# A change to a kernel

A Trainium2 kernel in raw Bass for eight cores. Each change is traced through the code before it is run; then its result is given, and at the end why.

## The inputs

From the reference program:

~~~python
kernel_name = 'mk_conv_preact_d1_conv_nchw192_9b1ea6'
_drawn_inputs = setup_inputs
def setup_inputs(seed: int = 0):
    np.random.seed(seed)
    _w = jnp.asarray
    def _rec_inputs():
        import jax
        import jax.numpy as jnp
        _gk = jax.random.key(seed)
        x = -0.0002221 + 1 * jax.random.normal(jax.random.fold_in(_gk, 1), (2, 192, 256, 256), jnp.float32)
        return x
    x = _rec_inputs()
    def _L0_conv_setup():
        import jax, jax.numpy as jnp
        import numpy as np
        DIM = 192
        HEADS = 8
        EPS = 1e-12
        def _l2norm(t):
            n = jnp.sqrt(jnp.sum(t * t, axis=-1, keepdims=True))
            return t / jnp.maximum(n, EPS)
        key = jax.random.key(seed)
        k1, k2, k3, k4 = jax.random.split(key, 4)
        b, c, h, w = (2, DIM, 256, 256)
        x = jax.random.normal(k1, (b, c, h, w), dtype=jnp.float32)
        qkv_w = jax.random.normal(k2, (3 * c, c), dtype=jnp.float32) * (1.0 / np.sqrt(c))
        dw_w = jax.random.normal(k3, (3 * c, 1, 3, 3), dtype=jnp.float32) * (1.0 / 3.0)
        proj_w = jax.random.normal(k4, (c, c), dtype=jnp.float32) * (1.0 / np.sqrt(c))
        temperature = jnp.ones((HEADS, 1, 1), dtype=jnp.float32)
        return {'x': x, 'qkv_w': qkv_w, 'dw_w': dw_w, 'proj_w': proj_w, 'temperature': temperature}
    _L0_conv_all = _L0_conv_setup()
    _L0_conv_in = {k: v for k, v in _L0_conv_all.items() if k in ('qkv_w', 'dw_w', 'proj_w', 'temperature', )}
    del _L0_conv_all
    return {
        "x": x,
        "L0_conv_qkv_w": _L0_conv_in["qkv_w"],
        "L0_conv_dw_w": _L0_conv_in["dw_w"],
        "L0_conv_proj_w": _L0_conv_in["proj_w"],
        "L0_conv_temperature": _L0_conv_in["temperature"],
    }
def setup_inputs(seed=0):
    import zlib
    import numpy as np
    out = dict(_drawn_inputs(seed))
    spreads = {'L0_conv_temperature': (1.0, 0.2)}
    factors = {}
    for name, (base, spread) in spreads.items():
        noise = np.random.default_rng([zlib.crc32(name.encode()), seed]).standard_normal(out[name].shape)
        drawn = base * np.exp(spread * noise) if base else spread * noise
        out[name] = jnp.asarray(drawn.astype(out[name].dtype))
    for name, factor in factors.items():
        out[name] = (out[name] * factor).astype(out[name].dtype)
    return out
~~~

## The kernel

This version passes the check below. Parts that the changes do not touch are left out, as marked.

~~~python
from contextlib import ExitStack
import numpy as np
from concourse import mybir
ALU = mybir.AluOpType
ACT = mybir.ActivationFunctionType
F32 = mybir.dt.float32
AX_X = mybir.AxisListType.X
CORES = 8
P = 128
BATCH, C, H, W = 2, 192, 256, 256
HEADS, HC = 8, 24
CHUNKS = 8
ROWS1 = H // CHUNKS
ROW_GROUPS, CHUNK_GROUPS = 2, 2
ROWS2 = ROWS1 // ROW_GROUPS
OWN = CHUNKS // CHUNK_GROUPS
REST = C - P
SETS1, SETS2 = ROWS1 + 2, ROWS2 + 2
PAD = W + 2
LQ, LK = HC * OWN, HC * CHUNKS
GROUP = 32
MAIN_HEADS = P // GROUP
EXTRA = GROUP - HC
OUT_COLS = W + W // 2
LATE_HEADS = [6, 7, 4, 5]
# ... lines 26 to 38 left out
BANK = 512
DMA = 16
TAPS = [(dy, dx) for dy in range(3) for dx in range(3)]
LAST = len(TAPS) - 1
CHUNK_HALVES, ROW_PAIRS = "own chunks, others", "even rows, odd rows"
TILES = {"k0": (8, C, None), "q0": (4, 0, None), "k_rest": (4, C + P, CHUNK_HALVES), "q_rest": (4, P, ROW_PAIRS),
         "v0": (8, 2 * C, None), "v_rest": (4, 2 * C + P, CHUNK_HALVES)}
NAMES = list(TILES)
SLOTS = {name: n for name, (n, _, _) in TILES.items()}
STAGE1, STAGE2 = NAMES[:4], NAMES[4:]
FIRST_SLOT = {name: sum(SLOTS[m] for m in NAMES[:i]) for i, name in enumerate(NAMES)}
ALL_SLOTS = sum(SLOTS.values())
QK_SLOTS = sum(SLOTS[m] for m in STAGE1)
USED_BY = {"k0": "v0", "q0": "v_rest"}
RING_OF = {v: k for k, v in USED_BY.items()} | {m: m for m in STAGE1}
DVE_TILES = ["k0", "q0", "k_rest"]
PRODUCTS = {m: 3 if m == "k0" else 2 for m in DVE_TILES + STAGE2}
def products(m, r):
# ... lines 57 to 64 stand in the diff
    return sum(products(m, i) - 1 for i in range(r) if products(m, i)) + n
U_RING = {"k0": 4, "q0": 4, "k_rest": 4, "q_rest": 2}
def u_schedule():
    def fills(g):
        tiles = STAGE2 if g >= SETS1 else ["q_rest"] + DVE_TILES if g % 2 else DVE_TILES
# ... lines 70 to 78 left out
def small_fill_schedule():
    order = []
    for r in range(ROWS1):
        order += [(m, r, j) for m in ("k0", "q0") for j in range(SLOTS[m] // 2)]
        if r % 2 == 0:
            order += [("q_rest", r, j) for j in range(2)]
        order += [("k_rest", r, j) for j in range(2)]
        if r == 1:
            order += [("bias", 0, 0)]
# ... lines 88 to 105 stand in the diff
                     edge_mask_in, out):
    first_fills1, step_fills1, step_fills2 = u_schedule()
    u_order = first_fills1 + sum(step_fills1, []) + sum(step_fills2, [])
    u_index = {f: n for n, f in enumerate(u_order)}
    u_banks = [FIRST_BANKS[n % len(FIRST_BANKS)] if n < len(first_fills1) else n % 2 for n in range(len(u_order))]
    small_index = {f: n for n, f in enumerate(small_fill_schedule())}
    late_index = {f: n for n, f in enumerate(late_schedule())}
    def u_count(g, tile):
        return u_index[g, tile, SLOTS[tile] // 2 - 1] + 1
# ... lines 115 to 120 left out
    with ExitStack() as ctx:
        nc.disable_value_cache = True
        ctx.enter_context(nc.allow_non_contiguous_dma("norms of a few KB are permuted"))
        def sb(name, shape, dt=F32):
            return ctx.enter_context(nc.sbuf_tensor(name, shape, dt))
        def sem(name):
            return ctx.enter_context(nc.semaphore(name))
        w_main, w_rest = sb("w_main", [P, 3 * C]), sb("w_rest", [P, 3 * C])
        taps = sb("taps", [P, len(TILES), 9])
# ... lines 130 to 151 left out
        result = sb("result", [P, 2, OWN, OUT_COLS])
# ... lines 153 to 166 left out
        def conv_of(m, r):
            if m in STAGE1:
                return conv[m][r % 3]
            return conv[m][(r - 1) % 4] if r else conv[RING_OF[m]][(ROWS1 + r) % 3]
# ... lines 171 to 176 left out
        at = u_mem[:, u_start["q_rest"]:u_start["q_rest"] + 2 * CHUNKS * P].rearrange("p (s n) -> p s n", n=P)
        at_main = at[:, 0:CHUNKS]
        at_half = {"rest": at[:, CHUNKS:CHUNKS + OWN], "extra": at[:, CHUNKS + OWN:]}
        attended = [qk_mem[:, n * HEADS * W:(n + 1) * HEADS * W].rearrange("p (b w) -> p b w", b=4) for n in range(2)]
        proj = u_mem[:, u_start["k_rest"]:u_start["k_rest"] + HEADS * C].rearrange("p (h o) -> p h o", h=HEADS)
        v_extra = [u_mem[:, a:a + OWN * W].rearrange("p (s w) -> p s w", w=W)
                   for a in (u_start["k_rest"] + HEADS * C, u_start["k_rest"] + HEADS * C + OWN * W)]
        psum = ctx.enter_context(nc.psum_tensor("psum", [P, 8, BANK], F32))
# ... lines 185 to 193 stand in the diff
        gn_pe, gn_act, bn_folded = sem("gn_pe"), sem("gn_act"), sem("bn_folded")
        weights_scaled, bias_ready, pads_zeroed, diag_made = sem("weights_scaled"), sem("bias_ready"), sem("pads_zeroed"), sem("diag_made")
        x_loaded = [sem("x_loaded0"), sem("x_loaded1")]
        u_ready, u_evac = sem("u_ready"), sem("u_evac")
        product_made = {m: sem(f"product_made_{m}") for m in PRODUCTS}
        product_added = {m: sem(f"product_added_{m}") for m in PRODUCTS}
        taps_done = {m: sem(f"taps_done_{m}") for m in NAMES}
        small_ready, small_evac = sem("small_ready"), sem("small_evac")
        pair_half, pair_ready, pair_evac = sem("pair_half"), sem("pair_ready"), sem("pair_evac")
        squared = sem("squared")
        scores_done = sem("scores_done")
        sums_ready, roots_ready, norms_ready, norm_step = sem("sums_ready"), sem("roots_ready"), sem("norms_ready"), sem("norm_step")
        norms_stored, scales_loaded = sem("norms_stored"), sem("scales_loaded")
# ... lines 207 to 215 stand in the diff
        squares = [(m, r, part) for r in range(ROWS1) for m in STAGE1 if m != "q_rest" or r % 2 == 0 for part in range(SLOTS[m] // 4)]
        squared_at = {square: n + 1 for n, square in enumerate(squares)}
        def used(engine, m, r):
            engine.wait_ge(small_ready, small_index[m, r, SLOTS[m] // 2 - 1 if m != "q_rest" else 1] + 1)
# ... lines 220 to 222 left out
        def _(sp):
            x_gn = x_img.rearrange("c h w -> (c h) w").rearrange("(p r) w -> p r w", p=P)
            def gn_load(k):
                r, n = GN_PARTS[k]
                sp.dma_start(gn_in[k % GN_RING][:, 0:n * W], x_gn[:, r:r + n, :]).then_inc(gn_loaded[k % GN_RING], DMA)
            def load_set(g):
                if g >= 2:
                    sp.wait_ge(u_ready, set_count(g - 2))
# ... lines 231 to 237 left out
            for tile, source in ((group_avg[:, :], group_avg_in), (group_sel[:, :, :], group_sel_in),
                                 (w_main[:, :], w_qkv_t[0:P, :]), (w_rest[0:REST, :], w_qkv_t[P:C, :]),
                                 (w_rest[REST:P, :], w_qkv_t[P:C, :]), (edge_mask[:, :, :], edge_mask_in)):
                sp.dma_start(tile, source).then_inc(consts_loaded, DMA)
            load_set(0)
            for tile, source in ((taps[:, :, :], taps_in), (ident[:, :], ident_in),
                                 (temp[:, :], temperature.partition_broadcast(LQ))):
                sp.dma_start(tile, source).then_inc(late_consts_loaded, DMA)
            load_set(1)
            def copy_input(r):
                sp.dma_start(out[:, r], x_own[:, r]).then_inc(input_copied, DMA)
            for g in range(2, SETS1 + 4):
                load_set(g)
                if g % 2 and 5 <= g < 5 + 2 * ROWS2:
                    copy_input((g - 5) // 2)
            def load_proj():
                sp.wait_ge(taps_done["k_rest"], tap_count("k_rest", ROWS1 - 1, LAST))
# ... lines 255 to 264 stand in the diff
                sp.wait_ge(taps_done["v0"], tap_count("v0", r, LAST))
# ... lines 266 to 278 stand in the diff
                at = FIRST_SLOT
                sp.dma_start(k_norms[0:P, :], inv[:, at["k0"]:at["k0"] + CHUNKS]).then_inc(norms_stored, DMA)
                for half in range(2):
                    sp.dma_start(k_norms[P:C, OWN * half:OWN * (half + 1)],
                                 inv[REST * half:REST * (half + 1), at["k_rest"]:at["k_rest"] + CHUNKS // 2]).then_inc(norms_stored, DMA)
                sp.dma_start(q_norms[0:P, :], inv[:, at["q0"]:at["q0"] + OWN]).then_inc(norms_stored, DMA)
                for n in range(2):
                    sp.dma_start(q_norms[P:C, 2 * n:2 * n + 2],
                                 inv[REST * n:REST * (n + 1), at["q_rest"]:at["q_rest"] + 2]).then_inc(norms_stored, DMA)
                sp.wait_ge(norms_stored, 6 * DMA)
                sp.dma_start(row_scale[:, :], q_norms.rearrange("(h c) s -> (c s) h", h=HEADS)).then_inc(scales_loaded, DMA)
                sp.wait_ge(pair_ready, ROWS1 // 2)
                sp.dma_start(u_mem[0:LQ, u_start["q_rest"]:u_start["q_rest"] + HEADS * LK],
                             k_norms.rearrange("(o c) s -> o (c s)", o=1).partition_broadcast(LQ)).then_inc(scales_loaded, DMA)
            load_proj()
# ... lines 294 to 307 stand in the diff
                pool.wait_ge(product_made[m], made(m, r, n))
                pool.dma_start(conv_of(m, r), product_of[m], accum_op=ALU.add).then_inc(product_added[m], DMA)
            def add_products(tiles, r):
                for n in range(1, max(PRODUCTS[m] for m in tiles)):
                    for m in tiles:
# ... lines 313 to 322 stand in the diff
            for r in range(ROWS1):
                if r + 2 < ROWS1:
                    add_product("k0", r + 2, 2)
                if r % 2 and 1 < r and r + 2 < ROWS1:
                    add_product("q0", r + 2, 1)
                    add_product("k_rest", r + 2, 1)
                if r + 3 < ROWS1:
                    add_product("k0", r + 3, 1)
                if (r % 2 or r == 0) and r + 3 < ROWS1:
# ... lines 332 to 338 stand in the diff
                    pool.wait_ge(logits_ready, 1)
                    pool.memset(at, 0.0).then_inc(at_zeroed, 1)
# ... lines 341 to 346 stand in the diff
            pe.wait_ge(gn_dve, 1)
            pe.matmul(psum[:, 0, 0:2], group_avg[:, :], gn[:, 0:2], start=True, stop=True).then_inc(gn_pe, 1)
            pe.wait_ge(gn_dve, 2)
            pe.matmul(psum[:, 1, 0:2], group_sel[:, 0, :], gn[:, 4:6], start=True, stop=True)
            pe.matmul(psum[:, 1, 2:4], group_sel[:, 1, :], gn[:, 4:6], start=True, stop=True).then_inc(gn_pe, 1)
            for n in range(WARM_UP):
                pe.matmul(psum[:, 7, 0:W], group_avg[:, :], conv_mem[:, 35, :], start=n == 0, stop=n + 1 == WARM_UP)
            pe.wait_ge(gn_dve, 4)
            pe.wait_ge(weights_scaled, 2)
            def biases(tiles, bank, at=0):
                for i, m in enumerate(tiles, at):
                    n, col, halves = TILES[m]
                    rows, parts = (REST, 2) if halves else (P, 1)
                    for half in range(parts):
                        bias = bank[rows * half:rows * (half + 1), i:i + 1]
                        pe.matmul(bias, w_main[:, col:col + rows], gn_shift[:, 0:1], start=True, stop=False)
                        mm = pe.matmul(bias, w_rest[0:REST, col:col + rows], gn_shift[0:REST, 1:2], start=False, stop=True)
# ... lines 364 to 366 left out
            def first_conv(fills):
                for pair in (fills[n:n + 2] for n in range(0, len(fills), 2)):
                    last = []
                    for g, m, j in pair:
                        f = u_index[g, m, j]
                        if g not in seen:
                            seen.add(g)
                            pe.wait_ge(x_loaded[g % 2], DMA * (g // 2 + 1))
                        before = [n for n in range(f) if u_banks[n] == u_banks[f]]
                        if before:
                            pe.wait_ge(u_evac, before[-1] + 1)
                        n, col, halves = TILES[m]
                        bank = psum[:, u_banks[f], :]
                        s = 4 * (j // 2) + j % 2
                        parts = [(bank, P, s, g)]
                        if halves == CHUNK_HALVES:
                            parts = [(bank[REST * half:REST * (half + 1)], REST, OWN * half + s, g) for half in range(2)]
                        elif halves == ROW_PAIRS:
                            parts = [(bank[REST * half:REST * (half + 1)], REST, s, g - 1 + half) for half in range(2)]
                        for to, width, s, x_set in parts:
                            pe.matmul(to, w_main[:, col:col + width], x_ring[:, x_set % 2, s:s + 3:2, :], start=True, stop=False)
                        last.append((parts, col))
                    for parts, col in last:
                        for to, width, s, x_set in parts:
                            rows, slot = slice(REST * (s % 2), REST * (s % 2 + 1)), CHUNKS + s // 2
                            mm = pe.matmul(to, w_rest[rows, col:col + width], x_ring[rows, x_set % 2, slot:slot + 2, :],
                                           start=False, stop=True)
                        mm.then_inc(u_ready, 1)
# ... lines 395 to 428 left out
            def to_pixels(m, r, fills):
                for j in fills:
# ... lines 431 to 434 left out
                    for a in range(4):
# ... lines 436 to 442 left out
                        mm = pe.transpose(to, conv_of(m, r)[:, s, P * half:P * (half + 1)], ident[:, :])
                    mm.then_inc(small_ready, 1)
            def make_scores(r, heads_of=range(HEADS)):
                if 0 in heads_of:
                    pe.wait_ge(small_evac, max(small_index["k_rest", r, 1], small_index["q_rest", r - r % 2, 1]) + 1)
                for h in heads_of:
                    heads = slice(HC * h, HC * (h + 1))
                    for half in range(2):
                        mm = pe.matmul(psum[0:LQ, 4 + h // 2, LK * (h % 2):LK * (h % 2 + 1)],
# ... lines 452 to 477 left out
            biases(STAGE1[1:], psum[:, 3, :], 1).then_inc(gn_pe, 1)
            first_conv(first_fills1[4:])
            pe.wait_ge(bias_ready, 4)
            for r in range(ROWS1):
                if r:
                    by_pixels(r - 1, step_fills1[r])
                else:
                    first_conv(step_fills1[0])
                if r == 0:
                    for part in range(2):
                        convolve_row_pair(r, part)
                if r == 2:
# ... lines 490 to 496 stand in the diff
                pe.wait_ge(at_zeroed, 2)
                by_slot = logits_mem[0:LQ, :].rearrange("p (n s) -> p s n", s=CHUNKS)
                for j in range(4):
                    bank = late_bank(("attn", 0, j))
                    for i in range(OWN):
                        for g in range(4):
# ... lines 503 to 506 left out
                            mm = pe.matmul(bank[GROUP * g:GROUP * (g + 1), LQ * i:LQ * (i + 1)], by_slot[:, s, HC * h:HC * h + GROUP],
                                           ident[0:LQ, 0:LQ], start=True, stop=True)
                            if i == OWN - 1:
                                mm.then_inc(attn_transposed, 1)
            def attend_main(n):
                v0 = conv_of("v0", n)
                pe.wait_ge(taps_done["v0"], tap_count("v0", n, LAST))
                if n == 0:
                    pe.wait_ge(late_evac, 4)
                for s in range(CHUNKS):
                    for j in range(4):
                        f, rows = ("attended", n, j), slice(GROUP * j, GROUP * j + HC)
                        if s == 0:
                            free_late(f)
                        pe.matmul(late_bank(f)[:, 0:W], at_main[rows, s, :], v0[rows, s, :], start=s == 0, stop=s == CHUNKS - 1)
            def attend_half(n, phase):
                data = {"rest": conv_of("v_rest", n), "extra": v_extra[n % 2]}
                if phase == 0:
                    pe.wait_ge(taps_done["v_rest"], tap_count("v_rest", n, LAST))
                    pe.wait_ge(extra_copied[n % 2], EXTRA_COPIES * DMA * (n // 2 + 1))
                else:
                    pe.wait_ge(half_attended, 4 * (n + 1))
                for s in range(OWN):
                    for j in range(4):
                        part = "rest" if (j < 2) == (phase == 0) else "extra"
                        to = j if phase == 0 else (j + 2) % 4
                        rows = slice(GROUP * j, GROUP * j + HC)
                        mm = pe.matmul(late_bank(("attended", n, to))[:, W:2 * W], at_half[part][rows, s, :], data[part][rows, s, :],
                                       start=phase == 0 and s == 0, stop=phase == 1 and s == OWN - 1)
                        if s == OWN - 1:
                            mm.then_inc(attended_made if phase else half_attended, 1)
            def project(n):
                if n == 0:
                    pe.wait_ge(proj_loaded, DMA)
                order = [(h, j, half) for j in range(4) for half, h in enumerate((j, LATE_HEADS[j]))]
                for i, (h, j, half) in enumerate(order):
                    if half == 0:
                        pe.wait_ge(late_evac, late_index["attended", n, j] + 1)
                    for s in range(OWN):
                        f, rows = ("projected", n, s), slice(GROUP * s, GROUP * s + HC)
                        if i == 0:
                            free_late(f)
                        mm = pe.matmul(late_bank(f)[:, 0:W], proj[rows, h, 0:P], attended[n % 2][rows, j, W * half:W * (half + 1)],
                                       start=i == 0, stop=i == HEADS - 1)
                        if i == HEADS - 1:
# ... lines 552 to 636 stand in the diff
                for g, m, j in fills:
                    if g == SETS1 and j == 0:
                        act.wait_ge(bias_ready, 5)
                    if g == 0 and m == STAGE1[1] and j == 0:
                        act.wait_ge(bias_ready, 4)
                    f, t = u_index[g, m, j], g - first_set(m)
                    place = g % 4 if m != "q_rest" else g // 2 % 2
                    if j == 0 and g >= 4:
                        before = g - 4
                        if m == "q_rest":
                            act.wait_ge(pair_ready, (before - 1) // 2 + 1)
                        else:
                            tile, row, rows = (RING_OF[m], before, ROWS1) if before < SETS1 else (m, before - SETS1, ROWS2)
                            if row >= rows:
                                act.wait_ge(taps_done[tile], tap_count(tile, rows - 1, 5 if row == rows else LAST))
                            else:
                                if products(tile, row):
                                    act.wait_ge(product_made[tile], made(tile, row, products(tile, row) - 1))
                                row, k = (row - 1, 5) if products(tile, row) == 3 else (row, 2)
                                act.wait_ge(taps_done[tile], tap_count(tile, row, k))
                    act.wait_ge(u_ready, f + 1)
                    s0 = 4 * (j // 2) + j % 2
                    rows = u[m][:, place, s0:s0 + 3:2, 1:W + 1]
                    bank = psum[:, u_banks[f], :].rearrange("p (s w) -> p s w", s=2)
                    first = 1 if m == "q_rest" else 0
                    if t in (first, (SETS1 if m in STAGE1 else SETS2) - 1):
                        edge = 0 if t == first else 1
                        for s in range(2):
                            slot = FIRST_SLOT[m] + s0 + 2 * s
                            ins = act.activation(rows[:, s], bank[:, s], ACT.Identity, bias=edge_bias[:, edge, slot:slot + 1])
                    else:
                        i = NAMES.index(m)
                        ins = act.activation(rows, bank, ACT.Identity, bias=u_bias[:, i:i + 1])
                    ins.then_inc(u_evac, 1)
            def take_pixels(m, r, fills):
                for j in fills:
# ... lines 673 to 675 left out
                    if m == "k0":
                        to = k_t[:, j // 2, 0:P, 4 * (j % 2):4 * (j % 2 + 1)]
                    elif m == "k_rest":
                        to = k_t[:, j, P:C, :].rearrange("p c (e s) -> p c e s", e=2)
                    elif m == "q0":
                        to = q_t[:, r % 2, j, 0:P, :]
                    else:
                        to = q_t[:, :, j, P:C, :]
# ... lines 684 to 830 left out
            def take_attended(n):
                act.wait_ge(attended_made, 4 * (n + 1))
                if n >= 2:
                    act.wait_ge(projected, 12 * (n - 1))
                for j in range(4):
                    act.activation(attended[n % 2][:, j, :], late_bank(("attended", n, j)), ACT.Identity).then_inc(late_evac, 1)
            def take_out(n):
                if n >= 2:
                    act.wait_ge(out_stored[n % 2], DMA * (n // 2))
                act.wait_ge(projected, 12 * (n + 1))
                for s in range(OWN):
                    act.activation(result[:, n % 2, s, :], late_bank(("projected", n, s))[:, 0:OUT_COLS], ACT.Identity).then_inc(late_evac, 1)
            def exps():
                act.wait_ge(max_ready, 1)
                for h in range(HEADS):
                    ins = act.activation(logits[:, h, :], logits[:, h, :], ACT.Exp, bias=soft[:, 1, h:h + 1],
                                         accum_out=soft[:, 2, h:h + 1])
                ins.then_inc(exps_ready, 1)
# ... lines 849 to 865 stand in the diff
                if not attended_in(r):
                    take_u(sum(parts[1:], []))
                if r == 1:
# ... lines 869 to 886 stand in the diff
                dve.wait_ge(gn_read, parts)
                dve.bn_aggr(gn[:, 0:2], bn_stats[:, 0:6 * chunks]).then_inc(bn_folded, 1)
                dve.wait_ge(bn_folded, 1)
                dve.memset(bn_stats[:, FOLDED:FOLDED + 1], float(BN * chunks)).then_inc(bn_folded, 1)
                dve.tensor_copy(bn_stats[:, FOLDED + 1:FOLDED + 2], gn[:, 0:1]).then_inc(bn_folded, 1)
                dve.tensor_scalar(bn_stats[:, FOLDED + 2:FOLDED + 3], gn[:, 1:2], float(BN * chunks), None, ALU.mult).then_inc(bn_folded, 1)
            at = 0
            for k, (_, n) in enumerate(GN_PARTS):
                dve.wait_ge(gn_loaded[k % GN_RING], DMA * (k // GN_RING + 1))
# ... lines 896 to 931 left out
            def biases(part, bank):
                dve.wait_ge(gn_pe, 3 + part.start)
                dve.tensor_copy(u_bias[:, part], psum[:, bank, part]).then_inc(bias_ready, 1)
# ... lines 935 to 939 left out
            biases(slice(0, 1), 2)
            dve.wait_ge(late_consts_loaded, LATE_CONSTS * DMA)
            i = NAMES.index("q_rest")
            for half in range(2):
                rows = slice(REST * half, REST * (half + 1))
                ins = dve.tensor_tensor(diag[rows, :, :],
                                        ident[rows, rows].rearrange("p (o m) -> p o m", o=1).to_broadcast([REST, len(TAPS), REST]),
# ... lines 947 to 965 stand in the diff
                if k == products(m, r):
                    if k:
                        dve.wait_ge(product_added[m], DMA * added(m, r, k - 1))
                else:
                    dve.wait_ge(taps_done[m], tap_count(m, r, k - 1))
                if dx == 0 and (dy == 2 or r == 0) or (k == products(m, r) and r == 0):
                    dve.wait_ge(u_evac, u_count(g + dy, m))
                i = NAMES.index(m)
                if k == 0:
                    if m in STAGE2:
                        used(dve, RING_OF[m], ROWS1 - 3)
                    dve.tensor_scalar(acc, u[m][:, (g + dy) % 4, :, dx:dx + W], taps[:, i, k:k + 1], None, ALU.mult).then_inc(
# ... lines 978 to 981 left out
            def first_row(tiles, done=0):
                order = [(m, 3 * dy + dx) for dy in range(3) for m in tiles for dx in range(3)]
# ... lines 984 to 1010 left out
            def make_logits():
                dve.wait_ge(scores_done, ROWS1)
                dve.wait_ge(scales_loaded, 2 * DMA)
                small(dve.tensor_tensor(row_scale[:, :], row_scale[:, :], temp[:, :], ALU.mult), soft_step, 1)
                for h in range(HEADS):
                    ins = dve.scalar_tensor_tensor(logits[:, h, :], psum[0:LQ, 4 + h // 2, LK * (h % 2):LK * (h % 2 + 1)],
                                                   row_scale[:, h:h + 1], k_scale[:, h, :], ALU.mult, ALU.mult)
                small(ins, logits_ready, 1)
                small(dve.tensor_reduce(soft[:, 0], logits[:, :, :], AX_X, ALU.max), soft_step, 2)
                dve.tensor_scalar(soft[:, 1], soft[:, 0], -1.0, None, ALU.mult).then_inc(max_ready, 1)
            def divide():
                dve.wait_ge(exps_ready, 1)
                small(dve.reciprocal(soft[:, 3], soft[:, 2]), soft_step, 3)
                dve.tensor_tensor(logits[:, :, :], logits[:, :, :],
# ... lines 1025 to 1044 stand in the diff
def v_channels():
    main = [list(range(HC * h, HC * (h + 1))) for h in range(HEADS)]
    extra = main[4] + main[5]
    parts = [main[h] + extra[EXTRA * n:EXTRA * (n + 1)] for n, h in enumerate((0, 1, 2, 3, 6, 7))]
    return np.array(sum(parts, []))
def edge_masks(order, row_group):
    mask = np.ones((P, 2, ALL_SLOTS), np.float32)
    for m in NAMES:
        first, last = (True, True) if m in STAGE1 else (row_group == 0, row_group == ROW_GROUPS - 1)
        for half in range(2):
# ... lines 1055 to 1089 left out
        rows = np.stack(chunks, axis=2)
        rest = np.concatenate([rows[P:, :, 0::2], rows[P:, :, 1::2]])
# ... lines 1092 to 1115 left out
    for (b, own, r0), result in zip(places, results):
# ... lines 1117 to 1122 left out
~~~

## The check

Each version is built for the chip and then run in the instruction-level simulator with its race detector on. The run must end, and the outputs must be finite and agree with the reference within bounds. A version can fail by a data race, a semaphore race, a deadlock, NaN or inf, wrong values, a read of memory that it has not written, or a refusal by the build. The simulator fills memory that was never written with NaN and refuses most reads of bytes that still belong to an earlier tile.

## Change 1, to the kernel above

~~~diff
--- before.py
+++ after.py
@@ -57,8 +57,6 @@
     return 0 if r == 0 else min(2, PRODUCTS[m]) if r == 1 else PRODUCTS[m]
 def tap_count(m, r, k):
     return sum(len(TAPS) - products(m, n) for n in range(r)) + k - products(m, r) + 1
-def half_taps(m, half, k):
-    return tap_count(m, ROWS2 - 1, k) + half * (len(TAPS) - products(m, ROWS2 - 1))
 def made(m, r, n):
     return sum(products(m, i) for i in range(r)) + n + 1
 def added(m, r, n):
@@ -88,18 +86,21 @@
     return order
 def late_schedule():
     order = [("attn", 0, j) for j in range(4)]
-    for n in range(ROWS2):
+    for n in range(LAST_ROW - 2):
         order += [(what, n, j) for what in ("attended", "projected") for j in range(4)]
+    assert len(order) == END_FIRST
+    for what, n in END_ORDER:
+        order += [(what, n, j) for j in range(4)]
     return order
 FIRST_BANKS = [0, 1, 6, 7]
 WARM_UP = 7
-CAUGHT_UP = ROWS2 - 1
 LAST_ROW = ROWS2 - 1
-LATE_BANKS = 6
+LATE_BANKS, END_BANKS = 6, 8
+END_ORDER = [("attended", LAST_ROW - 2), ("attended", LAST_ROW - 1), ("projected", LAST_ROW - 2), ("projected", LAST_ROW - 1),
+             ("attended", LAST_ROW), ("projected", LAST_ROW)]
+END_FIRST = 4 + 8 * (LAST_ROW - 2)
 def attended_in(r):
-    if r < 2:
-        return []
-    return [r - 2] if r < CAUGHT_UP else [r - 2, r - 1] if r == CAUGHT_UP else [r - 1]
+    return [r - 2] if 2 <= r < LAST_ROW else []
 def parted(r, fills):
     return [fills] if r == 2 else [fills[n:n + 2] for n in range(0, len(fills), 2)]
 def conv_preact_core(nc, x_img, x_k, x_v, x_own, w_qkv_t, taps_in, proj_in, temperature, ident_in, group_avg_in, group_sel_in,
@@ -185,9 +186,11 @@
         def small_bank(f):
             return psum[:, 2 + small_index[f] % 2, :]
         def late_bank(f):
-            if f[:2] == ("projected", LAST_ROW) and f[2] >= 2:
-                return psum[:, f[2] - 2, :]
+            if late_index[f] >= END_FIRST:
+                return psum[:, (late_index[f] - END_FIRST) % END_BANKS, :]
             return psum[:, 2 + late_index[f] % LATE_BANKS, :]
+        def rest_bank(n, s):
+            return late_bank(("attended" if n == LAST_ROW else "projected", n, s))
         consts_loaded, late_consts_loaded = sem("consts_loaded"), sem("late_consts_loaded")
         gn_loaded = [sem(f"gn_loaded{q}") for q in range(GN_RING)]
         gn_read, gn_step, gn_dve = sem("gn_read"), sem("gn_step"), sem("gn_dve")
@@ -207,9 +210,10 @@
         logits_ready, max_ready, exps_ready, soft_step, attn_ready = (sem("logits_ready"), sem("max_ready"), sem("exps_ready"),
                                                                      sem("soft_step"), sem("attn_ready"))
         proj_loaded, at_zeroed, attn_transposed = sem("proj_loaded"), sem("at_zeroed"), sem("attn_transposed")
-        extra_copied, last_copied = [sem("extra_copied0"), sem("extra_copied1")], sem("last_copied")
+        extra_copied = [sem("extra_copied0"), sem("extra_copied1")]
         half_attended, attended_made, projected, late_evac = (sem("half_attended"), sem("attended_made"), sem("projected"),
                                                               sem("late_evac"))
+        last_main_evac = sem("last_main_evac")
         input_copied = sem("input_copied")
         out_stored = [sem("out_stored0"), sem("out_stored1")]
         CONSTS, LATE_CONSTS, EXTRA_COPIES = 6, 3, 12
@@ -255,10 +259,10 @@
                 sp.dma_start(proj, proj_in).then_inc(proj_loaded, DMA)
             v0_extra = [((GROUP * j + HC, OWN * half), REST * half + (EXTRA * j if j < 3 else GROUP)) for half in range(2) for j in range(4)]
             v_rest_extra = [((REST * half + GROUP * j + HC, 0), REST * half + GROUP + EXTRA * (j + 1)) for half in range(2) for j in range(2)]
-            def copy_extra(r, tile, sources, copied, px=slice(0, W)):
+            def copy_extra(r, tile, sources, copied):
                 for rows, to in sources:
-                    sp.dma_start(v_extra[r % 2][to:to + EXTRA, :, px],
-                                 conv_of(tile, r)[rows[0]:rows[0] + EXTRA, rows[1]:rows[1] + OWN, px]).then_inc(copied, DMA)
+                    sp.dma_start(v_extra[r % 2][to:to + EXTRA, :, :],
+                                 conv_of(tile, r)[rows[0]:rows[0] + EXTRA, rows[1]:rows[1] + OWN, :]).then_inc(copied, DMA)
             def gather_extra(r):
                 if r >= 2:
                     sp.wait_ge(attended_made, 4 * (r - 1))
@@ -266,13 +270,6 @@
                 copy_extra(r, "v0", v0_extra, extra_copied[r % 2])
                 sp.wait_ge(taps_done["v_rest"], tap_count("v_rest", r, LAST))
                 copy_extra(r, "v_rest", v_rest_extra, extra_copied[r % 2])
-            def gather_last():
-                sp.wait_ge(attended_made, 4 * (LAST_ROW - 1))
-                for e, copied in enumerate((extra_copied[LAST_ROW % 2], last_copied)):
-                    sp.wait_ge(taps_done["v0"], half_taps("v0", e, LAST))
-                    copy_extra(LAST_ROW, "v0", v0_extra, copied, slice(P * e, P * (e + 1)))
-                    sp.wait_ge(taps_done["v_rest"], half_taps("v_rest", e, LAST))
-                    copy_extra(LAST_ROW, "v_rest", v_rest_extra, copied, slice(P * e, P * (e + 1)))
             def store_norms():
                 sp.wait_ge(norms_ready, 1)
                 inv = nrm[:, 3]
@@ -294,14 +291,12 @@
             for r in range(ROWS2 + 1):
                 if r + 4 < SETS2:
                     load_set(SETS1 + r + 4)
-                if r - 1 == LAST_ROW:
-                    gather_last()
-                elif r:
+                if r:
                     gather_extra(r - 1)
                 if r == 1:
                     store_norms()
-            for q in range(2):
-                sp.wait_ge(out_stored[q], DMA * ROWS2 // 2)
+            sp.wait_ge(out_stored[0], DMA * ROWS2 // 2)
+            sp.wait_ge(out_stored[1], DMA * (ROWS2 // 2 + 1))
         @block.gpsimd
         def _(pool):
             def add_product(m, r, n):
@@ -313,10 +308,13 @@
                         if n < products(m, r):
                             add_product(m, r, n)
             def add_out(r):
-                pool.wait_ge(late_evac, late_index["projected", r, 3] + (5 if r == LAST_ROW else 1))
+                pool.wait_ge(late_evac, late_index["projected", r, 3] + 1)
                 if r == 0:
                     pool.wait_ge(input_copied, DMA * ROWS2)
                 pool.dma_start(out[:, r], result[:, r % 2], accum_op=ALU.add).then_inc(out_stored[r % 2], DMA)
+            def add_last(cols):
+                pool.dma_start(out[:, LAST_ROW, :, cols], result[:, LAST_ROW % 2, :, cols], accum_op=ALU.add).then_inc(
+                    out_stored[LAST_ROW % 2], DMA)
             for r in range(1, 3):
                 for m in DVE_TILES:
                     add_product(m, r, 1)
@@ -332,7 +330,7 @@
                     add_product("q0", r + 3, 1)
                     add_product("k_rest", r + 3, 1)
             add_products(STAGE2, 1)
-            for r in range(ROWS2 + 1):
+            for r in range(LAST_ROW):
                 if r + 2 < ROWS2:
                     add_products(STAGE2, r + 2)
                 if r == 1:
@@ -341,6 +339,12 @@
                     pool.memset(logits_mem[0:LQ, HEADS * LK:], 0.0).then_inc(at_zeroed, 1)
                 for n in attended_in(r):
                     add_out(n)
+            for n in (LAST_ROW - 2, LAST_ROW - 1):
+                add_out(n)
+            pool.wait_ge(last_main_evac, OWN)
+            add_last(slice(0, W))
+            pool.wait_ge(late_evac, len(late_index))
+            add_last(slice(W, OUT_COLS))
         @block.tensor
         def _(pe):
             pe.wait_ge(consts_loaded, CONSTS * DMA)
@@ -490,7 +494,12 @@
                     free_small(("bias", 0, 0))
                     biases(STAGE2, small_bank(("bias", 0, 0))).then_inc(small_ready, 1)
             def free_late(f):
-                if late_index[f] >= LATE_BANKS:
+                if late_index[f] >= END_FIRST + END_BANKS // 2:
+                    pe.wait_ge(late_evac, late_index[f] - END_BANKS + 1)
+                elif late_index[f] >= END_FIRST:
+                    pe.wait_ge(u_evac, len(u_order))
+                    pe.wait_ge(late_evac, END_FIRST - 4)
+                elif late_index[f] >= LATE_BANKS:
                     pe.wait_ge(late_evac, late_index[f] - LATE_BANKS + 1)
             def transpose_attn():
                 pe.wait_ge(attn_ready, 1)
@@ -552,85 +561,35 @@
                             mm.then_inc(projected, 1)
                 for i, (h, j, half) in enumerate(order):
                     for s in range(OWN):
-                        f, rows = ("projected", n, s), slice(GROUP * s, GROUP * s + HC)
+                        rows = slice(GROUP * s, GROUP * s + HC)
                         for e in range(2):
                             px = W * half + P * e
-                            mm = pe.matmul(late_bank(f)[REST * e:REST * (e + 1), W:OUT_COLS], proj[rows, h, P:C],
+                            mm = pe.matmul(rest_bank(n, s)[REST * e:REST * (e + 1), W:OUT_COLS], proj[rows, h, P:C],
                                            attended[n % 2][rows, j, px:px + P], start=i == 0, stop=i == HEADS - 1)
                             if i == HEADS - 1:
                                 mm.then_inc(projected, 1)
-            def attend_last(e):
-                r, px, late = LAST_ROW, slice(P * e, P * (e + 1)), slice(W + P * e, W + P * (e + 1))
-                v0, v_rest, extra = conv_of("v0", r), conv_of("v_rest", r), v_extra[r % 2]
-                pe.wait_ge(taps_done["v0"], half_taps("v0", e, LAST))
-                for s in range(CHUNKS):
-                    for j in range(4):
-                        f, rows = ("attended", r, j), slice(GROUP * j, GROUP * j + HC)
-                        if s == 0 and e == 0:
-                            free_late(f)
-                        pe.matmul(late_bank(f)[:, px], at_main[rows, s, :], v0[rows, s, px], start=s == 0, stop=s == CHUNKS - 1)
-                pe.wait_ge(taps_done["v_rest"], half_taps("v_rest", e, LAST))
-                if e == 0:
-                    pe.wait_ge(extra_copied[r % 2], EXTRA_COPIES * DMA * (r // 2 + 1))
-                else:
-                    pe.wait_ge(last_copied, EXTRA_COPIES * DMA)
-                for phase in range(2):
-                    if phase:
-                        pe.wait_ge(half_attended, 4 * (r + 1 + e))
-                    for s in range(OWN):
-                        for j in range(4):
-                            rest = (j < 2) == (phase == 0)
-                            to = j if phase == 0 else (j + 2) % 4
-                            rows = slice(GROUP * j, GROUP * j + HC)
-                            mm = pe.matmul(late_bank(("attended", r, to))[:, late], at_half["rest" if rest else "extra"][rows, s, :],
-                                           (v_rest if rest else extra)[rows, s, px], start=phase == 0 and s == 0, stop=phase == 1 and s == OWN - 1)
-                            if s == OWN - 1:
-                                mm.then_inc(attended_made if phase else half_attended, 1)
-            def project_last(e):
-                r = LAST_ROW
-                order = [(h, j, half) for j in range(4) for half, h in enumerate((j, LATE_HEADS[j]))]
-                if e == 0:
-                    pe.wait_ge(u_evac, len(u_order))
-                for i, (h, j, half) in enumerate(order):
-                    if half == 0:
-                        pe.wait_ge(late_evac, late_index["attended", r, j] + 1 + 4 * e)
-                    px = slice(W * half + P * e, W * half + P * (e + 1))
-                    for s in range(OWN):
-                        f, rows = ("projected", r, s), slice(GROUP * s, GROUP * s + HC)
-                        if i == 0 and e == 0 and s < 2:
-                            free_late(f)
-                        mm = pe.matmul(late_bank(f)[:, P * e:P * (e + 1)], proj[rows, h, 0:P], attended[r % 2][rows, j, px],
-                                       start=i == 0, stop=i == HEADS - 1)
-                        if i == HEADS - 1:
-                            mm.then_inc(projected, 1)
-                for i, (h, j, half) in enumerate(order):
-                    px = slice(W * half + P * e, W * half + P * (e + 1))
-                    for s in range(OWN):
-                        f, rows = ("projected", r, s), slice(GROUP * s, GROUP * s + HC)
-                        mm = pe.matmul(late_bank(f)[REST * e:REST * (e + 1), W:OUT_COLS], proj[rows, h, P:C], attended[r % 2][rows, j, px],
-                                       start=i == 0, stop=i == HEADS - 1)
-                        if i == HEADS - 1:
-                            mm.then_inc(projected, 1)
             by_pixels(ROWS1 - 1, step_fills2[0])
-            for r in range(1, ROWS2):
+            for r in range(1, LAST_ROW):
                 parts = parted(r, step_fills2[r])
                 first_conv(sum(parts[0:1], []))
                 if r == 2:
                     transpose_attn()
-                for i, n in enumerate(attended_in(r)):
+                for n in attended_in(r):
                     attend_main(n)
                     attend_half(n, 0)
-                    if i == 0:
-                        first_conv(sum(parts[1:2], []))
+                    first_conv(sum(parts[1:2], []))
                     attend_half(n, 1)
-                    if i == 0:
-                        first_conv(sum(parts[2:], []))
+                    first_conv(sum(parts[2:], []))
                     project(n)
                 if not attended_in(r):
                     first_conv(sum(parts[1:], []))
-            for e in range(2):
-                attend_last(e)
-                project_last(e)
+            for what, n in END_ORDER:
+                if what == "attended":
+                    attend_main(n)
+                    for phase in range(2):
+                        attend_half(n, phase)
+                else:
+                    project(n)
         @block.scalar
         def _(act):
             def take_u(fills):
@@ -849,17 +808,15 @@
             take_step(ROWS1 - 1, step_fills2[0])
             act.wait_ge(sums_ready, 1)
             act.activation(nrm[:, 0], sumsq[:, :], ACT.Sqrt).then_inc(roots_ready, 1)
-            for r in range(1, ROWS2):
+            for r in range(1, LAST_ROW):
                 parts = parted(r, step_fills2[r])
                 take_u(sum(parts[0:1], []))
                 if r == 2:
                     take_attn()
-                for i, n in enumerate(attended_in(r)):
-                    if i == 0:
-                        take_u(sum(parts[1:2], []))
+                for n in attended_in(r):
+                    take_u(sum(parts[1:2], []))
                     take_attended(n)
-                    if i == 0:
-                        take_u(sum(parts[2:], []))
+                    take_u(sum(parts[2:], []))
                     if r == 2:
                         begin_products(STAGE2, r + 2)
                     take_out(n)
@@ -869,18 +826,20 @@
                     exps()
                 if r != 2 and r + 2 < ROWS2:
                     begin_products(STAGE2, r + 2)
-            r = LAST_ROW
-            act.wait_ge(projected, 12 * (r - 1))
-            for e in range(2):
-                act.wait_ge(attended_made, 4 * (r + 1 + e))
-                for j in range(4):
-                    act.activation(attended[r % 2][:, j, :].rearrange("p (b e w) -> p b e w", b=2, e=2)[:, :, e],
-                                   late_bank(("attended", r, j)).rearrange("p (b e w) -> p b e w", b=2, e=2)[:, :, e],
-                                   ACT.Identity).then_inc(late_evac, 1)
-            act.wait_ge(out_stored[r % 2], DMA * (r // 2))
-            act.wait_ge(projected, 12 * r + 16)
+            for what, n in END_ORDER[:-1]:
+                if what == "attended":
+                    take_attended(n)
+                else:
+                    take_out(n)
+            act.wait_ge(out_stored[LAST_ROW % 2], DMA * (LAST_ROW // 2))
+            act.wait_ge(projected, 12 * LAST_ROW + OWN)
             for s in range(2):
-                act.activation(result[:, r % 2, s, :], late_bank(("projected", r, s))[:, 0:OUT_COLS], ACT.Identity).then_inc(late_evac, 1)
+                act.activation(result[:, LAST_ROW % 2, s, 0:W], late_bank(("projected", LAST_ROW, s))[:, 0:W], ACT.Identity).then_inc(
+                    last_main_evac, 1)
+            act.wait_ge(projected, 12 * ROWS2)
+            for s in range(2):
+                act.activation(result[:, LAST_ROW % 2, s, W:OUT_COLS], rest_bank(LAST_ROW, s)[:, W:OUT_COLS],
+                               ACT.Identity).then_inc(late_evac, 1)
         @block.vector
         def _(dve):
             def fold(parts, chunks):
@@ -947,19 +906,6 @@
                                         taps[rows, i, :].rearrange("p (k o) -> p k o", o=1).to_broadcast([REST, len(TAPS), REST]),
                                         ALU.mult)
             ins.then_inc(diag_made, 1)
-            def half_tap(m, half, k):
-                g, (dy, dx), first = SETS1 + LAST_ROW, TAPS[k], products(m, LAST_ROW)
-                px = slice(P * half, P * (half + 1))
-                acc = conv_of(m, LAST_ROW)[:, :, px]
-                if k > first:
-                    dve.wait_ge(taps_done[m], half_taps(m, half, k - 1))
-                elif half == 0:
-                    dve.wait_ge(product_added[m], DMA * added(m, LAST_ROW, k - 1))
-                if dx == 0 and dy == 2:
-                    dve.wait_ge(u_evac, u_count(g + dy, m))
-                i = NAMES.index(m)
-                dve.scalar_tensor_tensor(acc, u[m][:, (g + dy) % 4, :, dx + P * half:dx + P * (half + 1)], taps[:, i, k:k + 1], acc, ALU.mult,
-                                         ALU.add).then_inc(taps_done[m], 1)
             def tap(m, r, k):
                 g, (dy, dx) = first_set(m) + r, TAPS[k]
                 acc = conv_of(m, r)
@@ -1025,20 +971,20 @@
                                   soft[:, 3].rearrange("p (h o) -> p h o", o=1).to_broadcast([LQ, HEADS, LK]), ALU.mult).then_inc(attn_ready, 1)
             later = {(1, 3): sum_squares, (1, 4): norms, (2, 2): make_logits, (2, 6): divide}
             first_row(STAGE2)
-            for r in range(1, LAST_ROW):
+            for r in range(1, ROWS2):
                 order = [(m, k) for k in range(len(TAPS)) for m in STAGE2 if k >= products(m, r)]
                 for m, k in order:
                     tap(m, r, k)
                     if m == STAGE2[-1] and (r, k) in later:
                         later[r, k]()
-            for half in range(2):
-                for k in range(products("v0", LAST_ROW), len(TAPS)):
-                    for m in STAGE2:
-                        half_tap(m, half, k)
             dve.wait_ge(out_stored[LAST_ROW % 2], DMA * (LAST_ROW // 2))
-            dve.wait_ge(projected, 12 * LAST_ROW + 16)
+            dve.wait_ge(projected, 12 * LAST_ROW + OWN)
             for s in range(2, OWN):
-                dve.tensor_copy(result[:, LAST_ROW % 2, s, :], late_bank(("projected", LAST_ROW, s))[:, 0:OUT_COLS]).then_inc(late_evac, 1)
+                dve.tensor_copy(result[:, LAST_ROW % 2, s, 0:W], late_bank(("projected", LAST_ROW, s))[:, 0:W]).then_inc(last_main_evac, 1)
+            dve.wait_ge(projected, 12 * ROWS2)
+            for s in range(2, OWN):
+                dve.tensor_copy(result[:, LAST_ROW % 2, s, W:OUT_COLS], rest_bank(LAST_ROW, s)[:, W:OUT_COLS]).then_inc(
+                    late_evac, 1)
 def chunk_order(group):
     own = list(range(OWN * group, OWN * (group + 1)))
     return own + [s for s in range(CHUNKS) if s not in own]
~~~

### Trace

**1. Hunks, in order.**
- `half_taps` goes.
- `late_schedule` gains an end section. `END_ORDER`, `END_BANKS` and `END_FIRST` appear, `CAUGHT_UP` goes, and `attended_in` stops at step 14.
- `late_bank` uses eight banks at the end; `rest_bank` is new.
- `last_copied` goes; `last_main_evac` arrives.
- SP: `copy_extra` loses `px`, `gather_last` goes, and the final `out_stored` waits change.
- Pool: `add_out` loses its special count, `add_last` is new, and the loop is shortened.
- PE: `free_late`, `project` and the step loop change; the two `_last` functions go.
- ACT: the loop is shortened and an end order is added.
- DVE: `half_tap` goes, row 15 uses `tap`, and the final copies are split.

**2. Indices.** ROWS2 = 16, so LAST_ROW = 15 and END_FIRST = 4 + 8·13 = 108. Four "attn" entries plus 13 rows of 8 give 108, so the `assert` holds. The end section is attended13 108–111, attended14 112–115, projected13 116–119, projected14 120–123, attended15 124–127, projected15 128–131. `len(late_index)` is 132. The end banks are 0–3, 4–7, 0–3, 4–7, 0–3, 4–7.

**3. Does the change of bank formula let PE overwrite live banks?** Under the old formula, attended12 (100–103) is in banks 6, 7, 2, 3 and projected12 (104–107) in banks 4–7.
- Attended13 takes banks 0–3 and waits `u_evac, len(u_order)` and `late_evac, END_FIRST - 4` = 104. Count 104 covers attended12, the last user of banks 2 and 3. Banks 0 and 1 belong to the u fills.
- Attended14 index 112 is not below 108 + 4, so it waits 112 − 8 + 1 = 105, which is index 104 in the same bank 4. Index 115 waits 108, index 107 in bank 7.
- Projected13 waits 109–112, projected14 113–116, attended15 117–120, projected15 121–124.

Each wait names the previous holder of that very bank.

**4. Is `late_evac` counted the way those waits assume?** Up to row 12 it reaches 108. ACT then runs `END_ORDER[:-1]`: 112, 116, 120, 124, 128, all from one engine in schedule order. The last row's rest copies add two on ACT and two on DVE, giving 132. Only `pool.wait_ge(late_evac, len(late_index))` waits beyond 128, and it needs all four. `add_out(13)` waits 120 and `add_out(14)` waits 124, which match.

**5. Does `rest_bank(15, s)` clobber attended15?** It gives banks 0–3, columns 256–383, while attended15 fills all 512 columns there. The first loop of `project(15)` waits `late_index["attended", n, j] + 1` for j = 0..3, so 128 is reached before the rest loop begins. Those banks are therefore evacuated. The rest groups use `start=i == 0`; their e halves lie on partitions 0–63 and 64–127, separate quadrants, so by the Trainium skill's PSUM page neither clears the other's bits.

**6. Bank collision on the last row?** The first evacuation waits `12 * LAST_ROW + OWN` = 184, the four main groups of row 15. ACT reads banks 4 and 5, and DVE reads 6 and 7, while PE writes rest sums in 0–3. The second evacuation waits 192, when PE has no matmul left; ACT reads 0 and 1, DVE 2 and 3. The TensorE page has matmuls finish in program order, so 184 really means the main groups. Row tiles: `project` puts row tile s in bank s of its set. Phase 1 of `attend_half`, which moves tile j to bank (j+2)%4, is held by `half_attended` = 4·(n+1), which is 64 for row 15.

**7. Are buffers reused in time?** `take_attended(13)` waits projected 144, (14) waits 156 and (15) waits 168. Row 15 reuses `attended[1]`, last read by `project(13)`, and 168 is its end. `take_out(13)` waits `out_stored[1]` ≥ 96 (rows 1..11) and (14) waits `out_stored[0]` ≥ 112 (rows 0..12). The last copies wait `out_stored[1]` ≥ 112, which includes row 13. `gather_extra(15)` waits `attended_made` 56, rows 0..13, and so frees `v_extra[1]`. `attend_half(15)` waits 12·16·8 on `extra_copied[1]`; odd rows 1..15 supply eight gathers of 8 + 4 copies.

**8. Cycle in the end order?** PE runs A13, A14, P13, P14, A15, P15, and ACT evacuates in that order.
- P13 needs only `take_attended(13)`.
- `take_attended(14)` needs row 12 projected, done in step 14.
- A15 needs `take_out(13)`, which needs P13 (168) and Pool's `add_out(11)`.
- P15 needs `take_attended(15)`, after `take_out(14)` at 180, and P14 precedes P15.
- DVE finishes its row 15 taps before waiting on `projected`.
- Pool adds row 12 at r = 14, then 13 and 14.

No arrow points backward.

**9. DVE row 15.** `range(1, ROWS2)` calls `tap(m, 15, k)`, and `tap_count("v0", 15, LAST)` is what PE and SP now await. All printed uses of `half_taps` and `last_copied` are removed. `begin_products` and `add_products` run for r + 2 < 16, so row 15's products are still made at r = 13, inside the shortened loops.

**10. Do the shortened PE and ACT loops drop u fills?** Both now stop at r = 14, so `step_fills2[15]` would never be issued if it held anything, and `wait_ge(u_evac, len(u_order))` would hang. `u_schedule` is left out. The printed evidence is indirect: the ring holds four sets, SP's last load is set 17 at r = 13 (`r + 4 < SETS2`), and Pool's stage 1 adds row r + 3 products at step r, so fills there run at least three sets ahead. The same lead in stage 2 would put set 17 in step 14. The printed lines show no dropped fill, but this stays open.

**11. Final stores.** `add_last` writes columns 0–255 after `last_main_evac` = 4, then 256–383. The bytes are disjoint in `result` and `out`, so the DMA page's lost-accumulate warning does not apply between them. `input_copied` was awaited at row 0. `out_stored[1]` gets 7 + 2 increments of 16, and SP waits 16·9; `out_stored[0]` gets 8, and SP waits 128. Accumulating DMAs stay on GpSimd, as the DMA page requires, and the new copies read PSUM on ACT and DVE only.

**12. Weighing.** No printed line shows a fault. The riskiest new access is the rest sum of row 15 written into attended15's banks; the per-j `late_evac` wait, up to 128, closes it. The remaining risk is a hang if step 15 holds fills. The forecast is a pass.

Verdict before the run: it passes the check (chance of passing: 88 in 100).

### Result

The version passed the check. It also gave the right result on a Trainium2 chip.

## Why change 1 passed

A near version failed with a data race:

~~~text
PsumBankConflict: PSUM bank conflict (core 0): DVE READ(psum) and the earlier PE WRITE(psum) both use PSUM bank 6, partitions 0-31, and nothing orders them: the earlier instruction is PE instruction #5945 and engine DVE is only synchronized with PE instructions through #5932.
Prior Instruction I-7997 :  PE Matmult out=[dt.float32@psum_set+3328:[[4096, 64], [1, 128]]] in=[dt.float32@qk_mem_set+395520:[[6144, 24], [1, 128]], dt.float32@u_mem_set+1202528:[[18576, 24], [1, 64]]] start_tensor_calc=False stop_tensor_calc=False tile_size=(32, 64) tile_position=(64, 0) 
[cut]
~~~

From that version to this one:

~~~diff
--- before.py
+++ after.py
@@ -190,4 +190,6 @@
                 return psum[:, (late_index[f] - END_FIRST) % END_BANKS, :]
             return psum[:, 2 + late_index[f] % LATE_BANKS, :]
+        def rest_bank(n, s):
+            return late_bank(("attended" if n == LAST_ROW else "projected", n, s))
         consts_loaded, late_consts_loaded = sem("consts_loaded"), sem("late_consts_loaded")
         gn_loaded = [sem(f"gn_loaded{q}") for q in range(GN_RING)]
@@ -560,8 +562,8 @@
                 for i, (h, j, half) in enumerate(order):
                     for s in range(OWN):
-                        f, rows = ("projected", n, s), slice(GROUP * s, GROUP * s + HC)
+                        rows = slice(GROUP * s, GROUP * s + HC)
                         for e in range(2):
                             px = W * half + P * e
-                            mm = pe.matmul(late_bank(f)[REST * e:REST * (e + 1), W:OUT_COLS], proj[rows, h, P:C],
+                            mm = pe.matmul(rest_bank(n, s)[REST * e:REST * (e + 1), W:OUT_COLS], proj[rows, h, P:C],
                                            attended[n % 2][rows, j, px:px + P], start=i == 0, stop=i == HEADS - 1)
                             if i == HEADS - 1:
@@ -837,5 +839,5 @@
             act.wait_ge(projected, 12 * ROWS2)
             for s in range(2):
-                act.activation(result[:, LAST_ROW % 2, s, W:OUT_COLS], late_bank(("projected", LAST_ROW, s))[:, W:OUT_COLS],
+                act.activation(result[:, LAST_ROW % 2, s, W:OUT_COLS], rest_bank(LAST_ROW, s)[:, W:OUT_COLS],
                                ACT.Identity).then_inc(late_evac, 1)
         @block.vector
@@ -982,5 +984,5 @@
             dve.wait_ge(projected, 12 * ROWS2)
             for s in range(2, OWN):
-                dve.tensor_copy(result[:, LAST_ROW % 2, s, W:OUT_COLS], late_bank(("projected", LAST_ROW, s))[:, W:OUT_COLS]).then_inc(
+                dve.tensor_copy(result[:, LAST_ROW % 2, s, W:OUT_COLS], rest_bank(LAST_ROW, s)[:, W:OUT_COLS]).then_inc(
                     late_evac, 1)
 def chunk_order(group):
~~~

Row 15's main columns are evacuated early, on `projected, 12 * LAST_ROW + OWN` = 184, while PE is still summing that row's rest columns. Those reads use the banks of projected15, 4 to 7, so the rest sums must lie elsewhere. `rest_bank` puts them in attended15's banks 0 to 3, and the waits `late_index["attended", n, j] + 1` (up to 128) ensure those banks are already evacuated.

The near version used `late_bank(f)` instead. Its message shows the result: a PE write at offset 3328 = 6·512 + 256, which is bank 6, column W, partitions 0 to 63. With `tile_position=(64, 0)` that is s = 2. DVE reads bank 6 but is ordered only through PE #5932, not #5945. The message does not print the DVE read, but it can only be the s = 2 copy of columns `0:W`: the later copy waits for 192, after PE's last matmul.

The columns are disjoint, but the PSUM page of the Trainium skill counts any two engines in one bank × quadrant as a collision, and the message applies the same rule. Moving the second evacuation to `rest_bank` as well makes ACT and DVE read the sums where they now are.

The trace in hindsight. The forecast was right. Step 6 decided it: at 184 the readers hold banks 4 to 7 while PE writes 0 to 3, and at 192 PE has no matmul left. Step 5 supplied the other half, the wait up to 128 before attended15's banks are overwritten. The near version fails exactly where step 6 looked. Step 10 rested on left-out lines of `u_schedule`, inferring the lead of the stage 2 fills from stage 1; the passing run settles that no needed fill was dropped, since `pe.wait_ge(u_evac, len(u_order))` was met.

To carry over. When an evacuation is split so that a bank's first columns are read while PE still sums its others, check every PE write after the released count by bank × quadrant, not by column. If the sums move to another bank, check that its last reader is awaited first.
